# A change to a kernel

A Trainium2 kernel in raw Bass. Each change is traced through the code before it is run; then its result is given, and at the end why.

## The inputs

From the reference program:

~~~python
kernel_name = 'mk_adaln_attn_ffn_d4_seqx_r8_3d57d4'
~~~

The reference program's inputs, by name, type and shape:

~~~text
x: float32 [8, 256, 128]
cond_1024: float32 [8, 128]
fside_Bx1x1024x16_0: float32 [8, 1, 128, 16]
L0_cond_W1: float32 [128, 128]
L0_cond_b1: float32 [128]
L0_cond_W2: float32 [128, 128]
L0_cond_b2: float32 [128]
L0_attn_Wq: float32 [128, 128]
L0_attn_Wk: float32 [128, 32]
L0_attn_Wv: float32 [128, 32]
L0_attn_Wo: float32 [128, 128]
L0_cond2_Wx: float32 [128, 512]
L0_cond2_Wh: float32 [128, 512]
L0_cond2_b: float32 [512]
L0_ffn_weight: float32 [128, 128]
L0_ffn_bias: float32 [128]
L1_attn_w_qkv: float32 [128, 384]
L1_attn_w_proj: float32 [128, 128]
L1_cond2_router_w: float32 [8, 128]
L1_cond2_router_t_w: float32 [8, 128]
L1_cond2_router_bias: float32 [8]
L1_cond2_sw1: float32 [256, 128]
L1_cond2_sw3: float32 [256, 128]
L1_cond2_sw2: float32 [128, 256]
L1_cond2_rw1: float32 [8, 64, 128]
L1_cond2_rw2: float32 [8, 128, 64]
L1_ffn_Wg: float32 [128, 8]
L1_ffn_W1: float32 [8, 128, 256]
L1_ffn_b1: float32 [8, 256]
L1_ffn_W2: float32 [8, 256, 128]
L1_ffn_b2: float32 [8, 128]
L2_cond_Wx: float32 [128, 512]
L2_cond_Wh: float32 [128, 512]
L2_cond_b: float32 [512]
L2_attn_W_in: float32 [128, 128]
L2_attn_W_k: float32 [256, 128]
L2_attn_W_v: float32 [256, 128]
L2_attn_W_q: float32 [256, 128]
L2_attn_W_beta: float32 [256, 128]
L2_attn_b_beta: float32 [8, 32]
L2_attn_W_out: float32 [128, 256]
L2_cond2_Wx: float32 [128, 128]
L2_cond2_Wh: float32 [128, 128]
L2_cond2_b: float32 [128]
L2_ffn_w_gate: float32 [512, 128]
L2_ffn_w_up: float32 [512, 128]
L2_ffn_w_down: float32 [128, 512]
L3_cond_W: float32 [128, 128]
L3_cond_fc_bias: float32 [128]
L3_attn_Wq: float32 [128, 128]
L3_attn_Wk: float32 [128, 128]
L3_attn_Wv: float32 [128, 128]
L3_attn_Wg: float32 [128, 128]
L3_cond2_Wx: float32 [128, 512]
L3_cond2_Wh: float32 [128, 512]
L3_cond2_b: float32 [512]
L3_ffn_router_w: float32 [8, 128]
L3_ffn_gate_w: float32 [8, 128, 256]
L3_ffn_gate_b: float32 [8, 256]
L3_ffn_up_w: float32 [8, 128, 256]
L3_ffn_up_b: float32 [8, 256]
L3_ffn_down_w: float32 [8, 256, 128]
L3_ffn_down_b: float32 [8, 128]
~~~

## The kernel

This version passes the check below. Parts that the changes do not touch are left out, as marked.

~~~python
from contextlib import ExitStack
import numpy as np
import concourse.bass as bass
from concourse import mybir
F32 = mybir.dt.float32
I32 = mybir.dt.int32
BF16 = mybir.dt.bfloat16
ALU = mybir.AluOpType
ACT = mybir.ActivationFunctionType
AX_X = mybir.AxisListType.X
RMAX = bass.bass_isa.ReduceOp.max
RADD = bass.bass_isa.ReduceOp.add
B, T, D = 8, 256, 128
TOK = B * T
P = 128
CHUNK = 512
NCHUNK = TOK // CHUNK
# ... lines 18 to 43 left out
def lstm_stage(nc, tag, x, dst, wx, wh, bias, h0):
    with ExitStack() as stack:
# ... lines 46 to 64 left out
        def ifg(n, lo=0, hi=3):
            w, m = divmod(n, LW)
            return bank[w % 2][:, (3 * m + lo) * B:(3 * m + hi) * B]
        def o_gate(n):
            w, m = divmod(n, LW)
            return bank[1 - w % 2][:, IFG + m * B:IFG + (m + 1) * B]
        by_step = dst.rearrange("p (b t) -> p t b", t=T)
        with nc.Block() as block:
# ... lines 73 to 89 left out
            def _(pe):
# ... lines 91 to 102 left out
                def step_products(n):
                    w, m = divmod(n, LW)
# ... lines 105 to 128 left out
                for n in range(T):
                    step_products(n)
                    w, m = divmod(n, LW)
# ... lines 132 to 134 left out
            def _(act):
# ... lines 136 to 147 left out
                for n in range(T):
                    w, m = divmod(n, LW)
# ... lines 150 to 211 left out
def recurrent_stages(nc, tag, x, y, wx, wh, bias, w_in, w_tok, w_q, beta_bias, w_out, sel_v, mask_r, mask_k, mask_q, mask_l, gate_sel,
                     r_wx, r_wh, r_bias, h0, ident, ident_bf):
    with ExitStack() as stack:
# ... lines 215 to 280 left out
        with nc.Block() as block:
            @block.tensor
            def _(pe):
# ... lines 284 to 371 left out
                def unread(into):
                    nc.tensor.matmul(into[:, P:CHUNK], w_part[0][:, 0:P], w_part[0][:, 0:3 * P], start=True, stop=True)
                def project(w, step):
# ... lines 375 to 381 left out
                    if 2 <= step < 8:
                        what, part = divmod(step - 2, 2)
# ... lines 384 to 407 left out
                def output(w, step):
                    if step >= 12:
                        h, part = divmod(step - 12, 2)
# ... lines 411 to 427 left out
                for k in range(BODIES + 1):
                    lstm, proj, delta, out, rnn = waves(k)
                    for step in range(TC):
# ... lines 431 to 438 left out
                        if delta is not None:
                            if lstm is None:
                                unread(o_ps[:, 0, :])
# ... lines 442 to 456 left out
                        for _ in range(UNREAD[lstm is not None, delta is not None]):
                            unread(d_ps)
# ... lines 459 to 461 left out
            def _(act):
# ... lines 463 to 541 left out
                for k in range(BODIES + 1):
                    lstm, proj, delta, out, rnn = waves(k)
                    for step in range(TC):
# ... lines 545 to 554 left out
                        later, at = divmod(k * TC + step + 1, TC)
# ... lines 556 to 815 left out
            def _(sp):
# ... lines 817 to 848 left out
                def load_kn(w):
# ... lines 850 to 852 left out
                    for c in range(4):
                        h, g = divmod(c, 2)
# ... lines 855 to 1283 left out
NEXP = 8
# ... lines 1285 to 1316 left out
def expert_stage(nc, tag, src, x, router, w_gate, b_gate, w_up, b_up, w_down, b_down, rank, ident):
    glu = w_up is not None
    with ExitStack() as stack:
# ... lines 1320 to 1337 left out
        with nc.Block() as block:
            @block.gpsimd
            def _(pool):
                pool.sem_inc(s["log_psum"], 1)
                with pool.Fori(0, NCHUNK) as c:
# ... lines 1343 to 1345 left out
            def _(pe):
# ... lines 1347 to 1370 left out
                with pe.Fori(0, NCHUNK) as c:
# ... lines 1372 to 1399 left out
            def _(act):
                with act.Fori(0, NCHUNK) as c:
# ... lines 1402 to 1416 left out
            def _(dve):
# ... lines 1418 to 1443 left out
                        dve.wait_ge(chain, at + 2)
                        nc.vector.tensor_scalar(norm[:, :], norm[:, :], 1e-9, None, ALU.add).then_inc(chain, 1)
                        dve.wait_ge(chain, at + 3)
                        nc.vector.reciprocal(best[:, :], norm[:, :]).then_inc(chain, 1)
                        dve.wait_ge(chain, at + 4)
                        nc.vector.tensor_tensor(share, buf, over_experts(best[:, :]), ALU.mult).then_inc(s["share_ready"], 1)
                        nc.vector.sem_inc(chain, 1)
                    else:
                        nc.vector.tensor_tensor(share, prob, picked, ALU.mult).then_inc(s["share_ready"], 1)
                        nc.vector.sem_inc(chain, 1)
                def turned_shares(c):
                    dve.wait_ge(s["share_psum"], c + 1)
                    nc.vector.tensor_copy(share_t[:, :], turn_ps[0:NEXP, :]).then_inc(s["share_t_ready"], 1)
                def output_biases(c):
                    dve.wait_ge(s["bias_psum"], c + 1)
                    nc.vector.tensor_copy(acc[:, :, :].rearrange("p a d -> p (a d)"), log_ps[:, :]).then_inc(s["bias_ready"], 1)
                def hidden_layer(c, e):
                    for n in range(2):
                        unit = 2 * NEXP * c + 2 * e + n
                        dve.wait_ge(s["sig_ready"], unit + 1)
                        nc.vector.scalar_tensor_tensor(part[:, n, :], h_ps[:, 2 * n, :], b_gate[:, e, n:n + 1],
                                                       sig[:, n, :], ALU.add, ALU.mult).then_inc(s["part_ready"], 1)
                        dve.wait_ge(s["part_ready"], unit + 1)
                        if e >= 2:
                            dve.wait_ge(s["out_psum"], NEXP * c + e - 1)
                        nc.vector.scalar_tensor_tensor(hidden[:, e % 2, n, :], h_ps[:, 2 * n + 1, :],
                                                       b_up[:, e, n:n + 1], part[:, n, :], ALU.add,
                                                       ALU.mult).then_inc(s["h_ready"], 1)
                def add_expert(c, e):
                    dve.wait_ge(s["out_psum"], NEXP * c + e + 1)
                    if e == 0:
                        dve.wait_ge(s["bias_ready"], c + 1)
                    else:
                        dve.wait_ge(s["acc_ready"], TILES * (NEXP * c + e))
                    for a in range(TILES):
                        nc.vector.scalar_tensor_tensor(acc[:, a, :], out_ps[:, e % 2, a, :], share[:, a, e:e + 1],
                                                       acc[:, a, :], ALU.mult, ALU.add).then_inc(s["acc_ready"], 1)
                with dve.Fori(0, NCHUNK) as c:
                    route(c)
                    if glu:
                        hidden_layer(c, 0)
                    turned_shares(c)
                    if glu:
                        hidden_layer(c, 1)
                    output_biases(c)
                    for e in range(NEXP):
                        if glu and 1 <= e < NEXP - 1:
                            hidden_layer(c, e + 1)
                        add_expert(c, e)
                    dve.wait_ge(s["turn_psum"], c + 1)
                    here = x[:, bass.ds(c * CHUNK, CHUNK)]
                    nc.vector.tensor_tensor(here, turn_ps[:, :], here, ALU.add).then_inc(s["x_added"], 1)
def lstm_expert_stage(nc, tag, x, hs, wx, wh, bias, h0, router, w_gate, b_gate, w_up, b_up, w_down, b_down, rank, ident):
    with ExitStack() as stack:
        mem = Memory(nc, stack, tag)
        gates, both = mem.sb("gates", [P, 4 * B]), mem.sb("both", [P, 2 * B])
        state, out_gate = gates[:, 3 * B:4 * B], mem.sb("out_gate", [P, B])
        half_bias, bias_wide = mem.sb("half_bias", [P, 4]), mem.sb("bias_wide", [P, CHUNK])
        h_ring = mem.sb("h_ring", [P, 2 * LW, B])
        h_rest, h_low = mem.sb("h_rest", [P, B]), mem.sb("h_low", [P, B], BF16)
        w_scaled, w_rest = mem.sb("w_scaled", [P, 4 * P]), mem.sb("w_rest", [P, 4 * P])
        w_part = [mem.sb(f"w_part{n}", [P, 4 * P], BF16) for n in range(3)]
        wx_half = mem.sb("wx_half", [P, 4 * P])
        small = {n: mem.sb(n, [P, TILES, NEXP]) for n in ("prob", "buf", "buf2", "picked", "share", "score")}
        best, norm = mem.sb("best", [P, TILES]), mem.sb("norm", [P, TILES])
        prob, buf, buf2, picked, share, score = (small[n][:, :, :] for n in small)
        share_t = mem.sb("share_t", [NEXP, CHUNK])
        silu, hidden = mem.sb("silu", [P, 2, CHUNK]), mem.sb("hidden", [P, 2, 2, CHUNK])
        acc = mem.sb("acc", [P, TILES, P])
        bank = [mem.ps(f"bank{n}", [P, CHUNK]) for n in range(2)]
        gate_ps, up_ps, cell_ps = mem.ps("gate_ps", [P, 2, CHUNK]), mem.ps("up_ps", [P, CHUNK]), mem.ps("cell_ps", [P, CHUNK])
        tanh_c, state_ps = cell_ps[:, 0:B], cell_ps[:, B:2 * B]
        out_ps = mem.ps("out_ps", [P, 2, TILES, P])
        logits = out_ps[:, 0, 0, 0:TILES * NEXP].rearrange("p (a e) -> p a e", e=NEXP)
        whole = [out_ps[:, k, :, :].rearrange("p a d -> p (a d)") for k in range(2)]
        names = ("bias_half", "bias_wide_ready", "w_split", "wx_ready", "opened", "biased", "table_ready", "gates_psum", "o_psum",
                 "gates_ready", "o_ready", "mul_ready", "cell_ready", "state_ready", "tanh_ready", "h_ready", "rest_ready", "low_ready", "saved",
                 "log_psum", "exp_in", "exp_ready", "chain", "share_ready", "share_psum", "share_t_ready", "down_bias_psum", "acc_set",
                 "gate_psum", "up_psum", "silu_ready", "hid_ready", "out_psum", "acc_ready", "turn_psum", "x_added")
        s = {n: mem.sem(n) for n in names}
# ... lines 1524 to 1532 stand in the diff
        def ifg(n, lo=0, hi=3):
            w, m = divmod(n, LW)
            return bank[w % 2][:, (3 * m + lo) * B:(3 * m + hi) * B]
# ... lines 1536 to 1541 stand in the diff
        def tokens(c, a=None):
            lo, hi = (c * CHUNK, (c + 1) * CHUNK) if a is None else (c * CHUNK + a * P, c * CHUNK + (a + 1) * P)
            return hs[:, lo:hi]
        with nc.Block() as block:
            @block.gpsimd
            def _(pool):
                nc.gpsimd.tensor_scalar(w_scaled[:, 0:3 * P], wh[:, 0:3 * P], 0.25, None, ALU.mult).then_inc(s["w_split"], 1)
                nc.gpsimd.tensor_scalar(w_scaled[:, 3 * P:4 * P], wh[:, 3 * P:4 * P], 0.5, None, ALU.mult).then_inc(s["w_split"], 1)
                pool.wait_ge(s["w_split"], 2)
                nc.gpsimd.tensor_copy(w_part[0][:, :], w_scaled[:, :]).then_inc(s["w_split"], 1)
                pool.wait_ge(s["w_split"], 3)
                nc.gpsimd.tensor_tensor(w_rest[:, :], w_scaled[:, :], w_part[0][:, :], ALU.subtract).then_inc(s["w_split"], 1)
                pool.wait_ge(s["w_split"], 4)
                nc.gpsimd.tensor_copy(w_part[1][:, :], w_rest[:, :]).then_inc(s["w_split"], 1)
                pool.wait_ge(s["w_split"], 5)
                nc.gpsimd.tensor_tensor(w_part[2][:, :], w_rest[:, :], w_part[1][:, :], ALU.subtract).then_inc(s["w_split"], 1)
                for w in range(LWAVES):
                    pool.wait_ge(s["h_ready"], (w + 1) * LW + 1)
                    nc.gpsimd.tensor_scalar(hs[:, w * LW * B:(w + 1) * LW * B],
                                            h_ring[:, w % 2 * LW:(w % 2 + 1) * LW, :].rearrange("p t b -> p (t b)"), 0.5, None,
                                            ALU.mult).then_inc(s["saved"], 1)
            @block.tensor
            def _(pe):
                def inputs(w, piece):
                    at, lo, hi = PIECES[piece]
                    g = (FIRST + (OUT_GATE,))[at]
                    if w >= 1:
                        pe.wait_ge(s["o_ready"], (w - 1) * LW + piece + 2)
                    pe.wait_ge(s["biased"], 2 * w + (2 if at == 3 else 1))
                    if at < 3:
                        into = bank[w % 2][:, 0:IFG].rearrange("p (t g b) -> p g t b", g=3, b=B)[:, at, lo:hi, :]
                    else:
                        into = bank[1 - w % 2][:, IFG:CHUNK].rearrange("p (t b) -> p t b", b=B)[:, lo:hi, :]
                    nc.tensor.matmul(into, wx_half[:, g * P:(g + 1) * P], x_b[:, :, w * LW + lo:w * LW + hi].rearrange("p b t -> p t b"),
                                     start=False, stop=False, skip_group_check=True)
                def step_products(n):
                    w, m = divmod(n, LW)
                    h_parts = high(h_ring[:, (n - 1) % (2 * LW), :]), high(h_rest[:, :]), h_low[:, :]
                    if m == BIAS_STEPS[1] + 1 and w + 1 < LWAVES:
                        pe.wait_ge(s["biased"], 2 * (w + 1) + 2)
                    for k in range(3):
                        pe.wait_ge(s[("h_ready", "rest_ready", "low_ready")[k]], n + 1)
                        for at, g in enumerate(FIRST):
                            for part in range(3 - k):
                                last = nc.tensor.matmul(ifg(n, at, at + 1), w_part[part][:, g * P:(g + 1) * P], h_parts[k],
                                                        start=False, stop=(k == 2), skip_group_check=True)
                    last.then_inc(s["gates_psum"], 1)
                    if m == BIAS_STEPS[0] + 1 and w + 1 < LWAVES:
                        pe.wait_ge(s["biased"], 2 * (w + 1) + 1)
                    for k in range(3):
                        for part in range(3 - k):
                            last = nc.tensor.matmul(o_gate(n), w_part[part][:, OUT_GATE * P:(OUT_GATE + 1) * P], h_parts[k],
                                                    start=False, stop=(k == 2), skip_group_check=True)
                    last.then_inc(s["o_psum"], 1)
                def first_layer(c, e, n, which):
                    unit = 2 * (NEXP * c + e) + n
                    if which == 0:
                        if unit >= 2:
                            pe.wait_ge(s["silu_ready"], unit - 1)
                        nc.tensor.matmul(gate_ps[:, n, :], w_gate[:, e, n * P:(n + 1) * P], tokens(c), start=True,
                                         stop=True).then_inc(s["gate_psum"], 1)
                    else:
                        if unit >= 1:
                            pe.wait_ge(s["hid_ready"], unit)
                        nc.tensor.matmul(up_ps[:, :], w_up[:, e, n * P:(n + 1) * P], tokens(c), start=True,
                                         stop=True).then_inc(s["up_psum"], 1)
                def unread(n):
                    c, q = divmod(n, QUARTER_STEPS)
                    units = 2 * NEXP * (c - 1) + (0 if q < FIRST_BLOCK else 2 if q < FIRST_BLOCK + BLOCK else 2 * NEXP)
                    if units >= 2:
                        pe.wait_ge(s["silu_ready"], units)
                    nc.tensor.matmul(gate_ps[:, 1, :], wx_half[:, 0:P], wx_half[:, :], start=True, stop=True)
                def second_layer(c, e, part):
                    pe.wait_ge(s["hid_ready"], 2 * (NEXP * c + e + 1))
                    if e == 0:
                        pe.wait_ge(s["exp_in"], c + 1)
                    elif e == 1:
                        pe.wait_ge(s["acc_set"], c + 1)
                    else:
                        pe.wait_ge(s["acc_ready"], 2 * (NEXP * c + e - 1))
                    for a in (2 * part, 2 * part + 1):
                        for n in range(2):
                            last = nc.tensor.matmul(out_ps[:, e % 2, a, :], hidden[:, e % 2, n, a * P:(a + 1) * P],
                                                    w_down[:, e, n, :], start=(n == 0), stop=(n == 1))
                    last.then_inc(s["out_psum"], 1)
                def experts(c, q):
                    if q == 0:
                        pe.wait_ge(s["saved"], (c + 1) * QUARTER_STEPS // LW)
                        if c >= 1:
                            pe.wait_ge(s["x_added"], c)
                        for a in range(TILES):
                            last = nc.tensor.matmul(logits[:, a, :], tokens(c, a), router, start=True, stop=True)
                        last.then_inc(s["log_psum"], 1)
                    if q == 9:
                        pe.wait_ge(s["share_ready"], c + 1)
                        for a in range(TILES):
                            last = nc.tensor.transpose(whole[1][0:NEXP, a * P:(a + 1) * P], share[:, a, :], ident)
                        last.then_inc(s["share_psum"], 1)
                    if q == 11:
                        pe.wait_ge(s["share_t_ready"], c + 1)
# ... lines 1642 to 1655 stand in the diff
                        last.then_inc(s["turn_psum"], 1)
                pe.wait_ge(s["wx_ready"], 2)
                for k in range(2):
                    last = nc.tensor.matmul(bank[k][:, :], wx_half[:, 0:P], x[:, 0:CHUNK], start=True, stop=True, skip_group_check=True)
                last.then_inc(s["opened"], 1)
                for piece in range(LW - 1):
                    inputs(0, piece)
                pe.wait_ge(s["w_split"], 6)
                for n in range(T):
                    step_products(n)
                    if experts_at(n):
                        experts(*experts_at(n))
                    if n >= FILL_FROM and n % QUARTER_STEPS in FREE_STEPS:
                        unread(n)
                    w, m = divmod(n, LW)
                    if w + 1 < LWAVES and m >= 1:
                        inputs(w + 1, m - 1)
                for q in range(MOE_STEPS):
                    experts(NCHUNK - 1, q)
            @block.scalar
            def _(act):
                def write_bias(w, which):
                    if which == 0:
                        nc.scalar.activation(bank[w % 2][:, 0:IFG], bias_wide[:, 0:IFG], ACT.Identity).then_inc(s["biased"], 1)
# ... lines 1680 to 1686 stand in the diff
                        act.wait_ge(s["gate_psum"], unit + 1)
                        if unit >= 2:
                            act.wait_ge(s["hid_ready"], unit - 1)
                        nc.scalar.activation(silu[:, n, :], gate_ps[:, n, :], ACT.Silu, bias=b_gate[:, e, n:n + 1]).then_inc(s["silu_ready"], 1)
                    if q == 2:
                        act.wait_ge(s["exp_in"], c + 1)
                        nc.scalar.activation(prob, score, ACT.Exp).then_inc(s["exp_ready"], 1)
                act.wait_ge(s["opened"], 1)
                act.wait_ge(s["bias_wide_ready"], 4)
                for which in range(2):
                    write_bias(0, which)
                act.wait_ge(s["cell_ready"], 1)
                nc.scalar.activation(tanh_c, state, ACT.Silu).then_inc(s["table_ready"], 1)
                act.wait_ge(s["table_ready"], 1)
                for n in range(T):
                    w, m = divmod(n, LW)
                    act.wait_ge(s["gates_psum"], n + 1)
                    nc.scalar.activation(gates[:, 0:3 * B], ifg(n), ACT.Tanh).then_inc(s["gates_ready"], 1)
                    act.wait_ge(s["o_psum"], n + 1)
                    nc.scalar.activation(out_gate[:, :], o_gate(n), ACT.Tanh).then_inc(s["o_ready"], 1)
                    act.wait_ge(s["cell_ready"], n + 2)
                    nc.scalar.activation(tanh_c, state_ps, ACT.Tanh, scale=0.5).then_inc(s["tanh_ready"], 1)
                    if w + 1 < LWAVES and m in BIAS_STEPS:
                        write_bias(w + 1, BIAS_STEPS.index(m))
                    if experts_at(n):
                        experts(*experts_at(n))
                for q in range(MOE_STEPS):
                    experts(NCHUNK - 1, q)
            @block.vector
            def _(dve):
                chain = s["chain"]
                def split(n):
                    h = h_ring[:, n % (2 * LW), :]
                    dve.wait_ge(s["h_ready"], n + 2)
                    nc.vector.tensor_tensor(h_rest[:, :], h, high(h), ALU.subtract).then_inc(s["rest_ready"], 1)
                    dve.wait_ge(s["rest_ready"], n + 2)
                    nc.vector.tensor_tensor(h_low[:, :], h_rest[:, :], high(h_rest[:, :]), ALU.subtract).then_inc(s["low_ready"], 1)
                def route(c, part):
                    at = CHAIN * c
                    if part == 0:
                        dve.wait_ge(s["log_psum"], c + 1)
                        nc.vector.tensor_reduce(best[:, :], logits, AX_X, ALU.max).then_inc(chain, 1)
                        dve.wait_ge(chain, at + 1)
                        nc.vector.tensor_tensor(score, logits, over_experts(best[:, :]), ALU.subtract).then_inc(s["exp_in"], 1)
                    if part == 1:
                        dve.wait_ge(s["exp_ready"], c + 1)
                        nc.vector.tensor_reduce(norm[:, :], prob, AX_X, ALU.add).then_inc(chain, 1)
                        dve.wait_ge(chain, at + 2)
                        nc.vector.reciprocal(best[:, :], norm[:, :]).then_inc(chain, 1)
                        dve.wait_ge(chain, at + 3)
                        nc.vector.tensor_tensor(prob, prob, over_experts(best[:, :]), ALU.mult).then_inc(chain, 1)
                        dve.wait_ge(chain, at + 4)
                        nc.vector.tensor_copy(score, prob).then_inc(chain, 1)
                    if part == 2:
                        dve.wait_ge(chain, at + 5)
                        nc.vector.tensor_reduce(best[:, :], score, AX_X, ALU.max).then_inc(chain, 1)
                        dve.wait_ge(chain, at + 6)
                        nc.vector.tensor_tensor(buf, score, over_experts(best[:, :]), ALU.is_equal).then_inc(chain, 1)
                        dve.wait_ge(chain, at + 7)
                        nc.vector.tensor_tensor(buf, buf, over_tiles(rank), ALU.mult).then_inc(chain, 1)
                        dve.wait_ge(chain, at + 8)
                        nc.vector.tensor_reduce(best[:, :], buf, AX_X, ALU.max).then_inc(chain, 1)
                    if part == 3:
                        dve.wait_ge(chain, at + 9)
                        nc.vector.tensor_tensor(picked, buf, over_experts(best[:, :]), ALU.is_equal).then_inc(chain, 1)
                        dve.wait_ge(chain, at + 10)
                        nc.vector.scalar_tensor_tensor(score, picked, -FAR, score, ALU.mult, ALU.add).then_inc(chain, 1)
                        dve.wait_ge(chain, at + 11)
                        nc.vector.tensor_reduce(best[:, :], score, AX_X, ALU.max).then_inc(chain, 1)
                        dve.wait_ge(chain, at + 12)
                        nc.vector.tensor_tensor(buf, score, over_experts(best[:, :]), ALU.is_equal).then_inc(chain, 1)
                    if part == 4:
                        dve.wait_ge(chain, at + 13)
                        nc.vector.tensor_tensor(buf, buf, over_tiles(rank), ALU.mult).then_inc(chain, 1)
                        dve.wait_ge(chain, at + 14)
                        nc.vector.tensor_reduce(best[:, :], buf, AX_X, ALU.max).then_inc(chain, 1)
                        dve.wait_ge(chain, at + 15)
                        nc.vector.tensor_tensor(buf2, buf, over_experts(best[:, :]), ALU.is_equal).then_inc(chain, 1)
                        dve.wait_ge(chain, at + 16)
                        nc.vector.tensor_tensor(picked, picked, buf2, ALU.add).then_inc(chain, 1)
                    if part == 5:
                        dve.wait_ge(chain, at + 17)
                        nc.vector.tensor_tensor(buf, prob, picked, ALU.mult).then_inc(chain, 1)
                        dve.wait_ge(chain, at + 18)
                        nc.vector.tensor_reduce(norm[:, :], buf, AX_X, ALU.add).then_inc(chain, 1)
                        dve.wait_ge(chain, at + 19)
                        nc.vector.tensor_scalar(norm[:, :], norm[:, :], 1e-9, None, ALU.add).then_inc(chain, 1)
                        dve.wait_ge(chain, at + 20)
                        nc.vector.reciprocal(best[:, :], norm[:, :]).then_inc(chain, 1)
                        dve.wait_ge(chain, at + 21)
                        if c >= 1:
                            dve.wait_ge(s["share_psum"], c)
                        nc.vector.tensor_tensor(share, buf, over_experts(best[:, :]), ALU.mult).then_inc(s["share_ready"], 1)
                def hidden_layer(c, e, n):
                    unit = 2 * (NEXP * c + e) + n
                    dve.wait_ge(s["silu_ready"], unit + 1)
                    dve.wait_ge(s["up_psum"], unit + 1)
                    if unit >= 4:
                        dve.wait_ge(s["out_psum"], unit - 2 - n)
                    nc.vector.scalar_tensor_tensor(hidden[:, e % 2, n, :], up_ps[:, :], b_up[:, e, n:n + 1], silu[:, n, :], ALU.add,
                                                   ALU.mult).then_inc(s["hid_ready"], 1)
                def add_expert(c, e, part):
                    dve.wait_ge(s["out_psum"], 2 * (NEXP * c + e) + 2)
                    if e == 0:
                        dve.wait_ge(s["acc_set"], c + 1)
                    else:
                        dve.wait_ge(s["acc_ready"], 2 * (NEXP * c + e - 1) + part + 1)
                    for a in (2 * part, 2 * part + 1):
                        last = nc.vector.scalar_tensor_tensor(acc[:, a, :], out_ps[:, e % 2, a, :], share[:, a, e:e + 1],
                                                              acc[:, a, :], ALU.mult, ALU.add)
                    last.then_inc(s["acc_ready"], 1)
                def experts(c, q):
                    if 1 <= q <= 4:
# ... lines 1800 to 1806 stand in the diff
                        dve.wait_ge(s["share_psum"], c + 1)
                        if c >= 1:
                            dve.wait_ge(s["down_bias_psum"], c)
                        nc.vector.tensor_copy(share_t[:, :], whole[1][0:NEXP, :]).then_inc(s["share_t_ready"], 1)
                    if q == 12:
                        dve.wait_ge(s["down_bias_psum"], c + 1)
                        if c >= 1:
                            dve.wait_ge(s["turn_psum"], c)
# ... lines 1815 to 1823 stand in the diff
                nc.vector.tensor_scalar(wx_half[:, 0:3 * P], wx[:, 0:3 * P], 0.5, None, ALU.mult).then_inc(s["wx_ready"], 1)
                nc.vector.tensor_copy(wx_half[:, 3 * P:4 * P], wx[:, 3 * P:4 * P]).then_inc(s["wx_ready"], 1)
                nc.vector.tensor_scalar(half_bias[:, 0:3], bias[:, 0:3], 0.5, None, ALU.mult).then_inc(s["bias_half"], 1)
                nc.vector.tensor_copy(half_bias[:, 3:4], bias[:, 3:4]).then_inc(s["bias_half"], 1)
                dve.wait_ge(s["bias_half"], 2)
                for at, g in enumerate(FIRST):
                    nc.vector.tensor_copy(bias_wide[:, 0:IFG].rearrange("p (t g b) -> p g t b", g=3, b=B)[:, at, :, :],
                                          half_bias[:, g:g + 1].unsqueeze(2).broadcast_to([P, LW, B])).then_inc(s["bias_wide_ready"], 1)
                nc.vector.tensor_copy(bias_wide[:, IFG:CHUNK].rearrange("p (t b) -> p t b", b=B),
                                      half_bias[:, OUT_GATE:OUT_GATE + 1].unsqueeze(2).broadcast_to([P, LW, B])).then_inc(s["bias_wide_ready"], 1)
                nc.vector.memset(state, 0.0).then_inc(s["cell_ready"], 1)
                nc.vector.tensor_scalar(h_ring[:, 2 * LW - 1, :], h0, 2.0, None, ALU.mult).then_inc(s["h_ready"], 1)
                split(-1)
                for n in range(T):
                    dve.wait_ge(s["gates_ready"], n + 1)
                    if n >= 1:
                        dve.wait_ge(s["state_ready"], n)
                    nc.vector.scalar_tensor_tensor(both[:, :], gates[:, 0:2 * B], 1.0, gates[:, 2 * B:4 * B], ALU.add,
                                                   ALU.mult).then_inc(s["mul_ready"], 1)
                    dve.wait_ge(s["mul_ready"], n + 1)
                    nc.vector.scalar_tensor_tensor(state_ps, both[:, B:2 * B], 0.5, both[:, 0:B], ALU.mult,
                                                   ALU.add).then_inc(s["cell_ready"], 1)
                    nc.vector.scalar_tensor_tensor(state, both[:, B:2 * B], 0.5, both[:, 0:B], ALU.mult,
                                                   ALU.add).then_inc(s["state_ready"], 1)
                    dve.wait_ge(s["tanh_ready"], n + 1)
                    if n % LW == 0 and n >= 2 * LW:
                        dve.wait_ge(s["saved"], n // LW - 1)
                    nc.vector.scalar_tensor_tensor(h_ring[:, n % (2 * LW), :], out_gate[:, :], 1.0, tanh_c, ALU.add,
                                                   ALU.mult).then_inc(s["h_ready"], 1)
                    if n + 1 < T:
                        split(n)
                    if experts_at(n):
                        experts(*experts_at(n))
                for q in range(MOE_STEPS):
                    experts(NCHUNK - 1, q)
PAIRS = NEXP // 2
def routed_cond_stage(nc, tag, src, dst, cond, router, router_t, router_bias, sw1, sw3, sw2, rw1, rw2, rank, ones, pick, ident_bf):
    with ExitStack() as stack:
        mem = Memory(nc, stack, tag)
        cond_w = mem.sb("cond_w", [P, B, NEXP])
        t_bias = mem.sb("t_bias", [P, B, NEXP])
        small = {n: mem.sb(n, [P, TILES, NEXP]) for n in ("prob", "buf", "buf2", "picked", "share", "share_rest", "score")}
        prob, buf, buf2, picked, share, share_rest, score = (small[n][:, :, :] for n in small)
        best, norm, have, even = (mem.sb(n, [P, TILES]) for n in ("best", "norm", "have", "even"))
        share_parts = mem.sb("share_parts", [P, TILES, 3, NEXP], BF16)
        share_t, pick_bf = mem.sb("share_t", [3 * NEXP, CHUNK], BF16), mem.sb("pick_bf", [3 * NEXP, CHUNK], BF16)
        sig, part = mem.sb("sig", [P, 2, CHUNK]), mem.sb("part", [P, 2, CHUNK])
        shared = mem.sb("shared", [P, 2, CHUNK])
        routed, scaled = mem.sb("routed", [P, PAIRS, CHUNK]), mem.sb("scaled", [P, PAIRS, CHUNK])
        h_ps, out_ps = mem.ps("h_ps", [P, PAIRS, CHUNK]), mem.ps("out_ps", [P, 2, CHUNK])
        log_ps, turn_ps = mem.ps("log_ps", [P, CHUNK]), mem.ps("turn_ps", [P, CHUNK])
        logits = log_ps[:, 0:TILES * NEXP].rearrange("p (a e) -> p a e", e=NEXP)
        names = ("cond_w_ready", "t_psum", "t_bias_ready", "pick_ready", "log_psum", "score_in", "prob_ready", "chain", "parts_ready",
                 "s_psum", "sig_ready", "part_ready", "shared_ready", "r_psum", "gelu_ready", "turn_psum", "share_t_ready",
                 "rep_psum", "scaled_ready", "s2_psum", "out_psum", "dst_ready")
        s = {n: mem.sem(n) for n in names}
        ROUTE = 25
        SEQS = CHUNK // T
        def here(c):
            return slice(c * CHUNK, (c + 1) * CHUNK)
        with nc.Block() as block:
            @block.gpsimd
            def _(pool):
                nc.gpsimd.tensor_copy(pick_bf[:, :], pick).then_inc(s["pick_ready"], 1)
            @block.tensor
            def _(pe):
                def token_logits(c):
                    if c >= 1:
                        pe.wait_ge(s["score_in"], c)
                    for a in range(TILES):
                        last = nc.tensor.matmul(logits[:, a, :], src[:, c * CHUNK + a * P:c * CHUNK + (a + 1) * P], router,
                                                start=True, stop=True)
                    last.then_inc(s["log_psum"], 1)
                def shared_first(c):
                    for n in range(2):
                        if c >= 1:
                            pe.wait_ge(s["scaled_ready"], PAIRS * (c - 1) + 2 * n + 2)
                        nc.tensor.matmul(h_ps[:, 2 * n, :], sw1[:, n * P:(n + 1) * P], src[:, here(c)], start=True, stop=True)
                        nc.tensor.matmul(h_ps[:, 2 * n + 1, :], sw3[:, n * P:(n + 1) * P], src[:, here(c)],
                                         start=True, stop=True).then_inc(s["s_psum"], 1)
# ... lines 1904 to 1939 left out
                for c in range(NCHUNK):
# ... lines 1941 to 1949 left out
                    if c + 1 < NCHUNK:
                        token_logits(c + 1)
                routed_second(NCHUNK - 1)
            @block.scalar
            def _(act):
# ... lines 1955 to 1961 left out
                for c in range(NCHUNK):
# ... lines 1963 to 1972 left out
                    if c + 1 < NCHUNK:
                        probabilities(c + 1)
                write_out(NCHUNK - 1)
            @block.vector
            def _(dve):
# ... lines 1978 to 2054 left out
                for c in range(NCHUNK):
# ... lines 2056 to 2062 left out
                scale_hidden(NCHUNK - 1)
def ternary_stage(nc, tag, src, x, w, bias, ones, ident):
    with ExitStack() as stack:
# ... lines 2066 to 2072 left out
        out = mem.sb("out", [P, NCHUNK, CHUNK])
        ps = mem.ps("ps", [P, NCHUNK, CHUNK])
# ... lines 2075 to 2080 left out
        with nc.Block() as block:
            @block.tensor
            def _(pe):
# ... lines 2084 to 2090 left out
                for c in range(NCHUNK):
# ... lines 2092 to 2094 left out
            def _(act):
                act.wait_ge(s["scales"], 5)
                for c in range(NCHUNK):
# ... lines 2098 to 2100 left out
            def _(dve):
# ... lines 2102 to 2118 left out
                for c in range(NCHUNK):
# ... lines 2120 to 2124 left out
                for c in range(NCHUNK):
# ... lines 2126 to 2130 left out
def bit_ffn_stage(nc, tag, src, x, w, ident, ident_bf):
    with ExitStack() as stack:
# ... lines 2133 to 2157 left out
        with nc.Block() as block:
# ... lines 2159 to 2178 left out
            def _(pe):
# ... lines 2180 to 2191 left out
                def gate_and_up(n):
                    g, m = divmod(n, GROUP)
# ... lines 2194 to 2239 left out
            def _(act):
                def scale_input(n):
                    g, m = divmod(n, GROUP)
# ... lines 2243 to 2460 left out
def retention_stage(nc, tag, src, x, wq, wk, wv, wg, cos, sin, decay, head_mean, run_mask):
    W3 = T + HALF
    VSTEP = RUNS * (P + HD)
    with ExitStack() as stack:
# ... lines 2465 to 2487 left out
        with nc.Block() as block:
# ... lines 2489 to 2505 left out
            def _(pe):
# ... lines 2507 to 2526 left out
                def project_gates():
                    for c in range(NCHUNK):
# ... lines 2529 to 2536 left out
                def scores(n, r):
                    if RUNS * n + r >= 1:
                        pe.wait_ge(s["part_ready"], RUNS * n + r)
                    else:
                        pe.wait_ge(s["silu_ready"], NCHUNK)
# ... lines 2542 to 2594 left out
            def _(act):
# ... lines 2596 to 2617 left out
                for c in range(NCHUNK):
# ... lines 2619 to 2639 left out
            def _(dve):
# ... lines 2641 to 2696 left out
                for c in range(NCHUNK):
# ... lines 2698 to 2700 left out
                dve.wait_ge(s["silu_ready"], NCHUNK)
# ... lines 2702 to 2802 left out
    places, at = {}, 0
# ... lines 2804 to 2812 left out
    for name, (at, shape) in places.items():
# ... lines 2814 to 2916 left out
~~~

## The check

Each version is built for the chip and then run in the instruction-level simulator with its race detector on. The run must end, and the outputs must be finite and agree with the reference within bounds. A version can fail by a data race, a semaphore race, a deadlock, NaN or inf, wrong values, a read of memory that it has not written, or a refusal by the build. The simulator fills memory that was never written with NaN and refuses most reads of bytes that still belong to an earlier tile.

## Change 1, to the kernel above

~~~diff
--- before.py
+++ after.py
@@ -1524,9 +1524,9 @@
         x_b = x.rearrange("p (b t) -> p b t", t=T)
         FIRST, OUT_GATE = (0, 1, 3), 2
         QUARTER_STEPS = T // NCHUNK
-        MOE_STEPS = 57
-        FREE_STEPS, FILL_FROM = (1, 2, 7, 8, 53, 54, 56, 57, 58, 59, 60, 61, 62, 63), T // NCHUNK - 6
-        FIRST_BLOCK, BLOCK = 3, 6
+        MOE_STEPS = 60
+        FREE_STEPS, FILL_FROM = (0, 1, 2, 7, 8, 10, 56, 57, 59, 60, 61, 62, 63), T // NCHUNK - 6
+        FIRST_BLOCK, BLOCK, SHARE_STEPS = 3, 6, 3
         CHAIN = 21
         BIAS_STEPS = (0, 1)
         PIECES = [(at, 4 * k, 4 * k + 4) for at in range(3) for k in range(4)] + [(3, 0, 6), (3, 6, 11), (3, 11, LW)]
@@ -1536,6 +1536,10 @@
         def o_gate(n):
             w, m = divmod(n, LW)
             return bank[1 - w % 2][:, IFG + m * B:IFG + (m + 1) * B]
+        def block_at(q):
+            if FIRST_BLOCK + BLOCK <= q < FIRST_BLOCK + BLOCK + SHARE_STEPS:
+                return -1, 0
+            return divmod(q - FIRST_BLOCK - (SHARE_STEPS if q >= FIRST_BLOCK + BLOCK else 0), BLOCK)
         def experts_at(n):
             c, q = divmod(n, QUARTER_STEPS)
             return (c - 1, q) if c >= 1 and q < MOE_STEPS else None
@@ -1642,14 +1646,14 @@
                         for a in range(TILES):
                             last = nc.tensor.matmul(out_ps[:, 1, a, :], share_t[:, a * P:(a + 1) * P], b_down, start=True, stop=True)
                         last.then_inc(s["down_bias_psum"], 1)
-                    e, at = divmod(q - FIRST_BLOCK, BLOCK)
+                    e, at = block_at(q)
                     if 0 <= e < NEXP and at < 4:
                         first_layer(c, e, at // 2, at % 2)
                     if 1 <= e < NEXP and at >= 4:
                         second_layer(c, e - 1, at - 4)
                     if e == NEXP and at < 2:
                         second_layer(c, NEXP - 1, at)
-                    if q == 55:
+                    if q == 58:
                         pe.wait_ge(s["acc_ready"], 2 * NEXP * (c + 1))
                         for a in range(TILES):
                             last = nc.tensor.transpose(out_ps[:, 0, a, :], acc[:, a, :], ident)
@@ -1680,7 +1684,7 @@
                     else:
                         nc.scalar.activation(bank[1 - w % 2][:, IFG:CHUNK], bias_wide[:, IFG:CHUNK], ACT.Identity).then_inc(s["biased"], 1)
                 def experts(c, q):
-                    e, at = divmod(q - FIRST_BLOCK, BLOCK)
+                    e, at = block_at(q)
                     if 0 <= e < NEXP and at in (1, 3):
                         n = at // 2
                         unit = 2 * (NEXP * c + e) + n
@@ -1800,7 +1804,7 @@
                         route(c, q - 1)
                     if q in (6, 8):
                         route(c, 4 + (q - 6) // 2)
-                    e, at = divmod(q - FIRST_BLOCK, BLOCK)
+                    e, at = block_at(q)
                     if 0 <= e < NEXP and at in (2, 4):
                         hidden_layer(c, e, (at - 2) // 2)
                     if q == 10:
@@ -1815,9 +1819,9 @@
                         nc.vector.tensor_copy(acc[:, :, :].rearrange("p a d -> p (a d)"), whole[1]).then_inc(s["acc_set"], 1)
                     if 2 <= e <= NEXP and at in (0, 1):
                         add_expert(c, e - 2, at)
-                    if q in (53, 54):
-                        add_expert(c, NEXP - 1, q - 53)
-                    if q == 56:
+                    if q in (56, 57):
+                        add_expert(c, NEXP - 1, q - 56)
+                    if q == 59:
                         dve.wait_ge(s["turn_psum"], c + 1)
                         here = x_b[:, :, c * QUARTER_STEPS:(c + 1) * QUARTER_STEPS].rearrange("p b t -> p t b")
                         nc.vector.tensor_tensor(here, whole[0].rearrange("p (t b) -> p t b", b=B), here, ALU.add).then_inc(s["x_added"], 1)
~~~

### Trace

1. The diff, hunk by hunk.
   - Constants: `MOE_STEPS` 57 to 60. `FREE_STEPS` gains 0, 10, 59 at new places and drops 53, 54, 58. `SHARE_STEPS = 3` is new. These steer `experts_at` and the PE's `unread`, which writes `gate_ps[:, 1, :]` and waits on `silu_ready`.
   - `block_at(q)`: a new map from step to (expert, place).
   - PE `experts`: uses `block_at`; the final transposes into `out_ps[:, 0]` move from q 55 to 58 (`acc_ready`, `turn_psum`).
   - ACT `experts`: uses `block_at` (`gate_ps`, `silu`, `silu_ready`).
   - DVE `experts`: uses `block_at` (`hidden`, `up_ps`, `hid_ready`).
   - DVE tail: the last `add_expert` moves to q 56, 57, and the addition to `x` moves to q 59 (`x_added`).

2. The map, with T = 256, NCHUNK = 4, QUARTER_STEPS = 64. For q = 0..2, `divmod(q - 3, 6)` gives (-1, 3..5). For q = 3..8 it gives (0, 0..5). For q = 9, 10, 11 the early return gives (-1, 0). From q = 12, `divmod(q - 6, 6)` gives (1, 0); q = 18 gives (2, 0); q = 48 gives (7, 0); q = 54 gives (8, 0); q = 59 gives (8, 5). Expert 0 keeps its place and experts 1 to 7 move three steps later. Every use tests `0 <= e`, `1 <= e`, `e == NEXP` or `2 <= e`, so -1 does nothing. No expert is lost or repeated.

3. Does the tail line up on the two engines? PE runs `second_layer(c, 7, 0)` and `(c, 7, 1)` at q 54 and 55. DVE runs `add_expert(c, 6, ...)` at q 54 and 55 and `add_expert(c, 7, ...)` at q 56 and 57. That brings `acc_ready` to 16(c + 1), which is what the PE at q 58 needs: `pe.wait_ge(s["acc_ready"], 2 * NEXP * (c + 1))`. DVE at q 59 waits for `turn_psum` c + 1. All are below 60, so `experts_at` and the closing `range(MOE_STEPS)` loops reach them. The next chunk's logits wait at q 0 for `x_added` c. This closes.

4. The share section on `out_ps[:, 1]`: PE transposes at q 9 after `share_ready`, DVE copies at q 10 after `share_psum`, PE multiplies at q 11 after `share_t_ready`, and DVE sets `acc` at q 12 after `down_bias_psum`. `second_layer(c, 0, ...)` now runs at q 16, 17 into `out_ps[:, 0]`, guarded by `exp_in`. `second_layer(c, 1, ...)` runs at q 22, 23, guarded by `acc_set`. The producer of each waited value comes earlier or in step with it. No hazard is added here.

5. The `unread` calls. The guard is `if n >= FILL_FROM and n % QUARTER_STEPS in FREE_STEPS: unread(n)`, with FILL_FROM = 58. Inside, `units = 2 * NEXP * (c - 1) + (0 if q < FIRST_BLOCK else 2 if q < FIRST_BLOCK + BLOCK else 2 * NEXP)`, and this line is outside the diff. First trips:
   - n = 59..63: c = 0, q ≥ 9, units = -16 + 16 = 0, so no wait. Nothing has used `gate_ps` yet.
   - n = 64, 65, 66: c = 1, q = 0, 1, 2, units = 0, no wait. The expert gates begin at q 3.
   - n = 71, 72: q = 7, 8, units = 2. The wait is for `silu_ready` 2.
   
   For the last pair: ACT performs unit 0 at q = 4 (at 1) and unit 1 at q = 6 (at 3). The PE's gate matmuls for them are at q = 3 and q = 5. So 2 is reached by n = 70 and the wait passes, and the reader of `gate_ps[:, 1, :]` has finished before it is overwritten.

6. The newly added 10: what does `unread(74)` wait for? n = 74 gives c = 1, q = 10. Since q is not below 3 and not below FIRST_BLOCK + BLOCK = 9, the last arm applies: units = 16 * 0 + 16 = 16. The call issues `pe.wait_ge(s["silu_ready"], 16)`.

7. Can `silu_ready` be 16 there? Its only printed increment in this stage is the ACT Silu activation, one per unit, each after `act.wait_ge(s["gate_psum"], unit + 1)`. By n = 74 the PE has issued gate matmuls for units 0 and 1 only. `first_layer(0, 1, 0, 0)`, which feeds unit 2, is at q = 12, i.e. n = 76, behind this wait in PE program order. So `gate_psum` stays at 2 and `silu_ready` stays at 2. The initial `nc.scalar.activation(tanh_c, state, ACT.Silu)` increments `table_ready`, so it adds nothing.

8. Does anything else free the PE? ACT at n = 75 waits for `gates_psum` 76, which needs the PE's `step_products(75)`. DVE at n = 75 waits for `gates_ready` 76 from ACT. The recurrence closes the ring. Pool waits for `h_ready` of a later wave. No engine can move. The Trainium skill's hang page names this class: an unsatisfiable set of semaphore waits.

9. Was the old list safe against this? The old steps with q ≥ 9 were 53 and up, where expert 7's second Silu (old block 45..50, place 3, q = 48) was already done, so 16 units was a true count. The new 56 and up are also safe: unit 15's Silu is at q = 51. Only 10 breaks the assumption that q ≥ 9 means all experts are past.

10. Could a race appear before n = 74? The remaining moved access is the x addition at q 59, which is never reached. At q 9 the transposes write bank `out_ps[:, 1]` while DVE's earlier logits reads concerned `out_ps[:, 0]`. The `unread` matmuls read only `wx_half`, complete since `wx_ready` 2, and share their bank with PE matmuls, which complete in program order, and with ACT reads already covered in step 5. Nothing earlier fails.

11. Weighing. The re-timed expert blocks are consistent. The fault is the filler step 10, whose wait asks for 16 Silu results when only 2 can exist and the rest lie behind the wait. It holds on every schedule and is met first, at n = 74. The forecast is a deadlock in the fused LSTM and expert stage.

Verdict before the run: it deadlocks (chance of passing: 2 in 100).

### Result

The version deadlocked.

~~~text
DeadlockException: Deadlock detected!
simulate(): machine quiescent with 30 timeline(s) still parked — deadlock:
  core 0 I-49607: parked on SemWait { wait: SyncWait { sync_type: semaphore, id: 155, ant_name: Some("l3r_h_ready"), wait_mode: sem_ge_imm, wait_value: Some(81), wait_reg: None }, receive_overhead_ns: 35 }
  core 0 I-51936: parked on SemWait { wait: SyncWait { sync_type: semaphore, id: 170, ant_name: Some("l3r_silu_ready"), wait_mode: sem_ge_imm, wait_value: Some(16), wait_reg: None }, receive_overhead_ns: 29 }
[cut]
~~~

## Trying a fix

Steps 6 and 7 found this: I-51936, parked on `l3r_silu_ready` for 16, is `unread(74)`; I-49607, wanting `l3r_h_ready` 81, is Pool behind it. The message is cut there. Steps 9 to 11 must ask for expert 0's two units, so the count moves and filler 10 stays.

~~~diff
--- before.py
+++ after.py
@@ -1612,5 +1612,5 @@
                 def unread(n):
                     c, q = divmod(n, QUARTER_STEPS)
-                    units = 2 * NEXP * (c - 1) + (0 if q < FIRST_BLOCK else 2 if q < FIRST_BLOCK + BLOCK else 2 * NEXP)
+                    units = 2 * NEXP * (c - 1) + (0 if q < FIRST_BLOCK else 2 if q < FIRST_BLOCK + BLOCK + SHARE_STEPS else 2 * NEXP)
                     if units >= 2:
                         pe.wait_ge(s["silu_ready"], units)
~~~

At q 10 the count becomes 2, 18 and 34 for c = 1, 2, 3. ACT supplies each at q 6, before the PE writes `gate_ps[:, 1, :]`; the next gate matmul is at q 12. Fillers from 56 on still ask for whole chunks, finished at q 51. The remaining risk is a fault in the moved tail that the deadlock hid, but its printed counts close. Chance of passing: 93 in 100.

The patched version passed the check.

The run confirms that the guard of filler 10 can be met and that nothing behind the deadlock fails the check; the patched version was not run on a chip. The patch cures the fault. It gives up no part of the change and adds no wait; it only lowers the count at q 9 to 11. "Steps 9 to 11" in the cause means these values of q, not steps of the trace.

## Why change 1 failed

The rule comes from the code: a count waited for must be reachable without instructions that stand behind the wait in the same engine's program. Before the change, the old `FREE_STEPS` had no entry from 9 to 52, so the last arm of `units` was never taken while Silu results of the chunk were still missing. A chip would hang too, since the Trainium skill's hang page lists unsatisfiable semaphore waits as a cause; not run there.

The trace in hindsight. The forecast was right, and by the real cause: steps 6 and 7 decided it, with step 8 closing the ring around it. Step 1 is false where it says `FREE_STEPS` "gains 0, 10, 59 at new places": 59 stands in the old tuple as well, so only 0 and 10 are gained, while 53, 54 and 58 are dropped. Nothing later rests on that. Step 8 is false where it has Pool wait for `h_ready` of a later wave: the message's 81 is `(w + 1) * LW + 1` with LW = 16 and w = 4, the wave of n = 64 to 79 in which n = 74 lies. Pool still cannot move, since `h_ready` reaches 76 at most. Step 10 names only the addition to `x` as a moved access not reached; the blocks of experts 1 to 7 from q 12, the last `add_expert` and the transposes at q 58 are moved too, and all stand behind n = 74. Step 9's finding that only 10 breaks the threshold agrees with the patched version, which keeps the list, corrects the threshold and passes. That pass also bears out steps 2 to 4 on the moved expert blocks and tail, which the deadlocked run did not get through.

To carry over. When a schedule is stretched and filler steps are added, recompute for each filler step, new or kept, the semaphore count its guard asks for, and compare it with the increments that any engine can make without an instruction that stands behind that wait in the waiting engine's program.
